# A change to a kernel

A Trainium2 kernel in raw Bass. Each change is traced through the code before it is run; then its result is given, and at the end why.

## The inputs

From the reference program:

~~~python
kernel_name = 'mk_audio_tower_d2_tok_audfeat256_r4_0c0dd4'
~~~

The reference program's inputs, by name, type and shape:

~~~text
x: float32 [64, 375, 16]
L0_tok_W: float32 [64, 256]
L0_tok_b: float32 [64]
L0_tok_gamma: float32 [64]
L0_tok_beta: float32 [64]
L0_attn_Wq: float32 [64, 64]
L0_attn_Wk: float32 [32, 64]
L0_attn_Wv: float32 [32, 64]
L0_attn_Wo: float32 [64, 64]
L0_ffn_gate_w: float32 [64, 8]
L0_ffn_gate_b: float32 [8]
L0_ffn_W1: float32 [8, 64, 128]
L0_ffn_b1: float32 [8, 128]
L0_ffn_W2: float32 [8, 128, 64]
L0_ffn_b2: float32 [8, 64]
L1_attn_x_mix: float32 [6, 64]
L1_attn_W_r: float32 [64, 64]
L1_attn_W_k: float32 [64, 64]
L1_attn_W_v: float32 [64, 64]
L1_attn_W_o: float32 [64, 64]
L1_attn_A_w: float32 [64, 64]
L1_attn_B_w: float32 [64, 64]
L1_attn_b_w: float32 [64]
L1_attn_A_a: float32 [64, 64]
L1_attn_B_a: float32 [64, 64]
L1_attn_b_a: float32 [64]
L1_attn_A_g: float32 [64, 128]
L1_attn_B_g: float32 [128, 64]
L1_attn_k_k: float32 [64]
L1_attn_k_a: float32 [64]
L1_attn_r_k: float32 [64]
L1_attn_gn_w: float32 [64]
L1_attn_gn_b: float32 [64]
L1_ffn_route_id: int32 [64]
L1_ffn_Wi: float32 [128, 64]
L1_ffn_bi: float32 [128]
L1_ffn_Wr: float32 [2, 16, 128, 128]
L1_ffn_br: float32 [2, 16, 128]
L1_ffn_Ws: float32 [2, 1, 128, 128]
L1_ffn_bs: float32 [2, 1, 128]
L1_ffn_Wo: float32 [64, 128]
L1_ffn_bo: float32 [64]
~~~

## The kernel

This version passes the check below. Parts that the changes do not touch are left out, as marked.

~~~python
import numpy as np
import concourse.bass as bass
from concourse import mybir
from contextlib import ExitStack
B, S_IN, F_IN = 64, 375, 16
PATCH, STRIDE, D = 16, 8, 64
T = (S_IN - PATCH) // STRIDE + 1
NH, NKV, HD = 8, 4, 8
E, HID = 8, 128
NR = 16
NL = 2
C = 4
PP = B // 2 // C
W = PP * T
LEVELS = (2, 4, 8, 16)
GT = 120
GROUPS_OF_TOKENS = W // GT
RT = 2 * GROUPS_OF_TOKENS
DECAY = -0.6065306597126334
SS_SCALE = 2.0 ** 20
NEG = -1.0e30
GROUPS = [
    [("tokA", 64), ("tokB", 64), ("mean", 128), ("cent", 128), ("vecs", 36)],
    [("wq", 128), ("wqr", 128), ("wk", 128), ("wkr", 128), ("wv", 2 * NKV * HD), ("cosq", T), ("sinq", T),
     ("cosk", T), ("sink", T), ("headmask", NH), ("identf", 128), ("wo", 128)],
    [("gw", 2 * E), ("gb", E), ("desc", E), ("b1", E), ("w1", E * HID), ("w2", E * D), ("b2", 128)],
    [("Wr", 128), ("Wk", 128), ("Wvf", 128), ("Aw", 128), ("Bw", 128), ("Aa", 128), ("Ba", 128),
     ("Ag", 128), ("Bg", 64), ("Wo", 128), ("reset", W), ("mask4", 4 * T), ("maskL", T), ("negm1", T),
     ("negm1T", T), ("eye2", 2 * T), ("levels", len(LEVELS) * 2 * T), ("row32", 1)],
    [("Wi", 128), ("Ws", NL * 128), ("WoT", 64), ("Rb", NL * 128)],
]
COL, GROUP_OF, N_CONST = {}, {}, 0
GROUP_RANGE = []
# ... lines 34 to 40 left out
VECS = ["tok_b", "gamma", "beta", "b_w", "b_a", "k_k", "k_a", "r_k", "gn_w", "gn_b", "bi", "bo",
        "eps_ln", "eps_gn", "zero", "ten_ln2", "mix0", "mix1", "mix2", "mix3", "mix4", "mix5", "eidx", "shared",
        "cw_mid", "cw_low", "rb_mid", "rb_low", "feat0", "feat1", "tok0", "tok1", "tok", "early0", "early1"]
H_, N_ = 0, W
def slot(i):
    return i * W
ATT_, Q_, KX_, PB_ = W, 5 * W, 6 * W, 14 * W
VD_ = PB_ + 1024
PT_ = VD_ + PP * 2 * NKV * 18
XT_ = PT_ + 1024
CH = T + 1
MIXED = ("wq", "wqr", "wk")
PH, HW = PP // 2, W // 2
CW_PARTS = ((0, 0, GT), (2, 0, GT), (1, 0, HW - GT), (1, HW - GT, GT))
HG = NH // 2
UNITS = PP // 2
HA = 4
M4_, L_, TT_, U_, Y_ = slot(11), slot(9), slot(3), slot(19), slot(3)
KR_ = slot(1)
X_, VT_, LT_, TB_, SA_ = ((slot(5), slot(7)), (slot(1), slot(17)), (slot(10), slot(15)),
                               (slot(5), slot(7)), (slot(5), slot(19)))
WG1_ = slot(19) + PP * D
ARENA = WG1_ + 2 * PP * 128
CW_ = slot(13) + 160
G_ = (slot(6), slot(17))
SEMS = """rb_steps r_steps g_steps cst0 cst1 cst2 cst3 cst4 cst_bf ids psum0 init oneka rb_split
r_id r_oh wsI wsum
tok_mm tok_y h0 ln_xc ln_sq ln_var ln_log ln_rs ln_out
q_mm q_mul q_sum k_mm k_mul k_sum kx_lo kx v_mm vd s_mm s_max s_sub s_exp pt_mm pt_ev pv_mm o_rec att
attT_mm attT wo_mm h1
gate_mm g_sub g_exp cw cwT_mm c_hi c_r c_mid cwT b2_mm b2_add
hid_mm gelu y_mm cwb_mm cwb y_mul acc
wmix delta xi xa xi_late rk_mm rk vw_mm vw aw_mm aw_aa aw_sg ab_mm ab g_hid g_sig gg_mm gg cs ep em kk0 kk_sq kk_mm kk_cl kk_ln kk_rs
kk bt0 bt tk kp kt kr1 krr krb bon0 bon_mm bon vt_mm vt vd_hi
m_mm m_ev lv1 tt1 ltb ttb lt32 sab x_mm x_ev t_mm t_ev u_mm u_ev y_mm2 y_ev z_mm z_ev w_mm sa o_mm o_ev
gn_a bonb gn_g ro_mm h3 f_mm f_relu r_mm r_relu fo_mm fo out_done""".split()
LNS = ["lt", "l1", "l2", "l3", "gn", "l4"]
SEMS += [f"x{c}" for c in range(C)] + [f"wg{l}_{c}" for l in range(NL) for c in range(C)]
LAG = 2
def schedule():
    order = []
    def stage(*steps):
        for name, i in steps:
            order.extend((name, i, c) for c in range(C))
    def norm(k):
        stage(("mean", k), ("var", k))
    stage(("tok", 0))
    norm(0)
# ... lines 89 to 107 left out
    order.append(("top2", 0, 0))
    stage(("hid", 0), ("hid", 1), ("cwT", 0), ("cw2", 0), ("b2", 0), ("cb", 0), ("y", 0))
    for i in range(1, E):
        stage(("cb", i))
# ... lines 112 to 130 left out
ORDER = schedule()
COUNT = {}
for _name, _i, _c in ORDER:
    COUNT[_name, _i, _c] = 1 + sum(1 for key in COUNT if key[0] == _name)
def audio_tower(nc, xT, consts, masks_bf, route, wr, out):
    fp32, bf16, i32 = mybir.dt.float32, mybir.dt.bfloat16, mybir.dt.int32
    ALU, ACT, AX = mybir.AluOpType, mybir.ActivationFunctionType, mybir.AxisListType
    ctx = ExitStack()
    with ctx:
        def sb(name, shape, dt):
            return ctx.enter_context(nc.sbuf_tensor(name, shape, dt))
        sem = {n: ctx.enter_context(nc.semaphore(n)) for n in SEMS}
        K = sb("K", [128, N_CONST], fp32)
        KB = sb("KB", [128, 128 + T + E * 128], bf16)
# ... lines 145 to 154 left out
        PS = ctx.enter_context(nc.psum_tensor("PS", [128, 2 * C, 512], fp32))
        def k(name, lo=0, hi=None, p0=0, p1=128):
            o, w = COL[name]
            return K[p0:p1, o + lo:o + (w if hi is None else hi)]
        def vec(name):
            o = COL["vecs"][0] + VECS.index(name)
            return K[:, o:o + 1]
        def a(c, off, n=W, p0=0, p1=128):
            return arena[p0:p1, c, off:off + n]
        def pair(ap, t=T):
            return ap.rearrange("q (p t) -> q p t", t=t)
        def bank(c, b, n=W, lo=0, p0=0, p1=128):
            return PS[p0:p1, 2 * c + b, lo:lo + n]
        def twin(c, lo=0):
            return PS[:, 2 * c:2 * c + 2, lo:lo + HW]
        def both(c, n=W):
            return PS[:, 2 * c:2 * c + 2, 0:n]
        def over_pairs(ap, n=PP):
            return ap.unsqueeze(1).broadcast_to([ap.shape[0], n, ap.shape[1]])
        def half(c, off, j, lo, n, rows=T):
            return arena[64 * j:64 * j + rows, c, off + lo:off + lo + n]
        def halves(ap):
            return ap.rearrange("q (b w) -> q b w", b=2)
        def to_bank(c, b, n, j, i, rows):
            return PS[64 * j:64 * j + rows, 2 * c + b, n * i:n * i + n]
        def kr(c):
            return a(c, KR_, 2 * W).rearrange("q (p u t) -> q p u t", u=2, t=T)
        def m2(c):
            return a(c, M4_, 4 * W).rearrange("q (p u t) -> q p u t", u=4, t=T)[:, :, 2, :]
        def values_of(c, hh):
            vd = a(c, VD_, PP * 2 * NKV * 18, 64 * hh, 64 * hh + 64).rearrange("q (x u) -> q x u", u=18)
            source = bank(c, 0, 512, 0, 64 * hh, 64 * hh + 64).rearrange("q (x d) -> q x d", d=HD)
            return vd[:, :, 9 * hh:9 * hh + HD], source
        def gate(r, n=C * RT * E):
            return a(0, slot(14) + C * RT * E * r, n)
        def part_bf(c, i):
            return a(c, slot(i), W // 2).bitcast(bf16)
        rtmp = a(0, ARENA - 4 * B, 4 * B, 0, 1).rearrange("q (r b) -> q r b", b=B)
        identb, maskb, selb = KB[:, 0:128], KB[:, 128:128 + T], KB[:, 128 + T:]
        LN_EXP = "natural_log_exp_and_others"
        NORM_SLOTS = {p: (slot(2), slot(3)) for p in LNS}
# ... lines 196 to 198 left out
        def _(sp):
            def load_consts(g):
                lo, hi = GROUP_RANGE[g]
                sp.dma_start(K[:, lo:hi], consts[:, lo:hi]).then_inc(sem[f"cst{g}"], 16)
            load_consts(0)
            for c in range(C):
                sp.dma_start(a(c, XT_, 2 * PP * CH), xT[:, c, :]).then_inc(sem[f"x{c}"], 16)
            sp.dma_start(rid[:], route[0:1, :]).then_inc(sem["ids"], 16)
            sp.dma_start(ridb[:], route[0:1, :].broadcast_to([3 * (NR + 1), B])).then_inc(sem["ids"], 16)
            load_consts(1)
            sp.dma_start(KB[:], masks_bf).then_inc(sem["cst_bf"], 16)
            for g in (4, 2, 3):
                load_consts(g)
            sp.wait_ge(sem["r_id"], 1)
            for l in range(NL):
                for c in range(C):
                    if l == 1:
                        sp.wait_ge(sem["h1"], c + 1)
                    for j in range(2):
                        for i in range(PP):
                            b = 32 * j + PP * c + i
                            e = sp.value_load(ride[0:1, b:b + 1], min_val=0, max_val=NR)
                            n = PP * j + i
                            dst = WG0[:, 2 * PP * c + n, :] if l == 0 else a(c, WG1_ + 128 * n, 128)
                            sp.dma_start(dst, wr[:, bass.ds(e * 128 + l * (NR + 1) * 128, 128)]).then_inc(
                                sem[f"wg{l}_{c}"], 16)
            for c in range(C):
                sp.wait_ge(sem["fo"], c + 1)
                sp.dma_start(out[:, c * W:(c + 1) * W], a(c, slot(6))).then_inc(sem["out_done"], 16)
            sp.wait_ge(sem["out_done"], 16 * C)
# ... lines 229 to 241 left out
            def shared_plus_identity():
                pool.wait_ge(sem["cst4"], 16)
                pool.wait_ge(sem["cst1"], 16)
                for l in range(NL):
                    ws = k("Ws", 128 * l, 128 * l + 128)
                    g.tensor_tensor(ws, ws, k("identf"), ALU.add).then_inc(sem["wsI"], 1)
            def add_shared(l, c):
                pool.wait_ge(sem["wsI"], l + 1)
                pool.wait_ge(sem[f"wg{l}_{c}"], 16 * 2 * PP)
                w = WG0[:, 2 * PP * c:2 * PP * (c + 1), :] if l == 0 else a(c, WG1_, 2 * PP * 128).rearrange(
                    "q (b n) -> q b n", n=128)
                shared = k("Ws", 128 * l, 128 * l + 128).unsqueeze(1).broadcast_to([128, 2 * PP, 128])
                g.tensor_tensor(w, w, shared, ALU.add).then_inc(sem["wsum"], 1)
# ... lines 255 to 304 left out
        def _(act):
            s = nc.scalar
            loaded = [None]
            def tables(name):
                if loaded[0] != name:
                    s.preload_act_table_set(name)
                    loaded[0] = name
            tables(LN_EXP)
            act.wait_ge(sem["cst0"], 16)
            for name, i, c in ORDER:
                n = COUNT[name, i, c]
                if name == "tok":
                    act.wait_ge(sem["tok_mm"], n)
                    s.activation(a(c, H_), bank(c, 0), ACT.Identity, bias=vec("tok_b")).then_inc(sem["tok_y"], 1)
                elif name == "mean":
                    sq = NORM_SLOTS[LNS[i]][1]
                    act.wait_ge(sem["ln_xc"], n)
                    if LNS[i] == "gn":
                        s.activation(a(c, sq), bank(c, 0), ACT.Square).then_inc(sem["ln_sq"], 1)
                    else:
                        s.activation(halves(a(c, sq)), twin(c), ACT.Square).then_inc(sem["ln_sq"], 1)
                elif name == "var":
                    sq = NORM_SLOTS[LNS[i]][1]
                    tables(LN_EXP)
                    act.wait_ge(sem["ln_var"], n)
                    if LNS[i] == "gn":
                        s.activation(a(c, sq), bank(c, 1), ACT.Ln, bias=vec("eps_gn")).then_inc(sem["ln_log"], 1)
                    else:
                        s.activation(halves(a(c, sq)), twin(c, HW), ACT.Ln, bias=vec("eps_ln")).then_inc(sem["ln_log"], 1)
                    act.wait_ge(sem["ln_log"], n)
                    s.activation(a(c, sq), a(c, sq), ACT.Exp, scale=-0.5).then_inc(sem["ln_rs"], 1)
                elif name == "kx":
                    act.wait_ge(sem["k_sum"], COUNT["k", 0, c])
# ... lines 338 to 363 left out
                elif name == "cwT":
                    act.wait_ge(sem["cwT_mm"], n)
                    s.copy(part_bf(c, 10), bank(c, 1)).then_inc(sem["c_hi"], 1)
                elif name == "cw2":
                    act.wait_ge(sem["c_r"], n)
                    s.copy(part_bf(c, 11), a(c, slot(5))).then_inc(sem["c_mid"], 1)
                elif name == "hid":
                    tables("gelu_and_others")
# ... lines 372 to 374 left out
                elif name == "cb":
                    act.wait_ge(sem["cwb_mm"], n)
                    s.copy(a(c, slot(8 + i % 2)), bank(c, 1)).then_inc(sem["cwb"], 1)
                elif name == "mixes":
# ... lines 379 to 386 left out
                elif name == "vw":
                    tables("sigmoid_and_others")
                    act.wait_ge(sem["vw_mm"], n)
                    s.copy(halves(a(c, slot(11))), twin(c))
                    s.activation(halves(a(c, slot(12))), twin(c, HW), ACT.Tanh).then_inc(sem["vw"], 1)
                    act.wait_ge(sem["kk0"], n)
                    s.activation(a(c, slot(4)), a(c, slot(3)), ACT.Square).then_inc(sem["kk_sq"], 1)
                elif name == "aw":
                    tables("sigmoid_and_others")
                    act.wait_ge(sem["aw_aa"], n)
                    s.activation(halves(a(c, slot(14))), twin(c, HW), ACT.Sigmoid, bias=vec("b_w")).then_inc(sem["aw_sg"], 1)
                elif name == "ab":
                    tables("sigmoid_and_others")
                    act.wait_ge(sem["ab_mm"], n)
                    s.activation(a(c, slot(15)), bank(c, 0), ACT.Sigmoid, bias=vec("b_a")).then_inc(sem["ab"], 1)
                elif name == "gh":
# ... lines 403 to 468 left out
        def _(dve):
# ... lines 470 to 503 left out
            def mixed_weights():
                dve.wait_ge(sem["cst3"], 16)
                dve.wait_ge(sem["q_mm"], C)
                dve.wait_ge(sem["k_mm"], C)
                for m, (name, u) in enumerate((("Wr", 0), ("Wk", 2), ("Aw", 1))):
                    v.tensor_scalar(k(MIXED[m]), k(name), vec(f"mix{u}"), None, ALU.mult).then_inc(sem["wmix"], 1)
            route_ids()
            small = RT * E
            for name, i, c in ORDER:
                n = COUNT[name, i, c]
                if name == "var":
                    out_, sq = NORM_SLOTS[LNS[i]]
                    dst = out_ if LNS[i] in ("lt", "gn") else N_
                    dve.wait_ge(sem["ln_rs"], n)
                    if LNS[i] == "gn":
                        v.tensor_tensor(a(c, dst), bank(c, 0), a(c, sq), ALU.mult).then_inc(sem["ln_out"], 1)
                    else:
                        v.tensor_tensor(halves(a(c, dst)), twin(c), halves(a(c, sq)), ALU.mult).then_inc(sem["ln_out"], 1)
                    if LNS[i] == "lt":
                        dve.wait_ge(sem["ln_out"], n)
# ... lines 524 to 538 left out
                elif name in ("q", "k"):
# ... lines 540 to 542 left out
                    dve.wait_ge(sem[f"{name}_mm"], n)
                    for to, lo, angle in ((d0, 0, f"cos{name}"), (d1, HW, f"sin{name}")):
                        last = v.tensor_tensor(
                            a(c, to).rearrange("q (b p t) -> q b p t", b=2, t=T),
                            twin(c, lo).rearrange("q b (p t) -> q b p t", t=T),
                            k(angle).unsqueeze(1).unsqueeze(1).broadcast_to([128, 2, PH, T]), ALU.mult)
                    last.then_inc(sem[f"{name}_mul"], 1)
# ... lines 550 to 583 left out
                    def step(instruction):
                        steps[0] += 1
                        instruction.then_inc(sem["g_steps"], 1)
                        dve.wait_ge(sem["g_steps"], steps[0])
                    def rows(r):
                        return gate(r).rearrange("q (r e) -> q r e", e=E)
                    def chunks(ap):
                        return ap.rearrange("q (c p e) -> q c p e", c=C, e=E)
                    def wide(ap):
                        return ap.unsqueeze(2).broadcast_to([128, C * RT, E])
# ... lines 594 to 617 left out
                        def thrice(r):
                            return gate(r)[:, cc * small:(cc + 1) * small].rearrange(
                                "q (p e) -> q p e", e=E).unsqueeze(2).broadcast_to([128, RT, 3, E])
                        v.tensor_tensor(a(cc, CW_, 3 * small).rearrange("q (p r e) -> q p r e", r=3, e=E), thrice(1),
                                        thrice(0), ALU.mult).then_inc(sem["cw"], 1)
                elif name == "cwT":
                    dve.wait_ge(sem["c_hi"], n)
                    v.scalar_tensor_tensor(out=a(c, slot(5)), in0=part_bf(c, 10), scalar=vec("cw_mid"), in1=bank(c, 1),
                                           op0=ALU.mult, op1=ALU.add).then_inc(sem["c_r"], 1)
                elif name == "cw2":
                    dve.wait_ge(sem["c_mid"], n)
                    v.scalar_tensor_tensor(out=part_bf(c, 12), in0=part_bf(c, 11), scalar=vec("cw_low"),
                                           in1=a(c, slot(5)), op0=ALU.mult, op1=ALU.add).then_inc(sem["cwT"], 1)
                elif name == "b2":
                    dve.wait_ge(sem["b2_mm"], n)
                    v.tensor_tensor(a(c, H_), a(c, H_), bank(c, 0), ALU.add).then_inc(sem["b2_add"], 1)
                elif name == "y":
# ... lines 635 to 646 left out
                elif name == "aw":
                    dve.wait_ge(sem["aw_mm"], n)
                    v.tensor_copy(halves(a(c, slot(13))), twin(c)).then_inc(sem["aw_aa"], 1)
                    dve.wait_ge(sem["aw_sg"], n)
# ... lines 651 to 664 left out
                elif name == "kk":
                    dve.wait_ge(sem["kk_mm"], n)
                    v.tensor_scalar(a(c, slot(4)), bank(c, 1), float(D), 1e-24, ALU.mult,
                                    ALU.max).then_inc(sem["kk_cl"], 1)
# ... lines 669 to 678 left out
                elif name == "bon":
                    dve.wait_ge(sem["bon_mm"], n)
                    v.scalar_tensor_tensor(out=a(c, slot(8)), in0=bank(c, 1), scalar=float(D), in1=a(c, slot(11)),
                                           op0=ALU.mult, op1=ALU.mult).then_inc(sem["bon"], 1)
                elif name == "m":
                    dve.wait_ge(sem["m_mm"], n)
                    src = PS[:, 2 * c:2 * c + 2, 0:10 * T].rearrange("q b (i u) -> q b i u", u=5 * T)
                    m4 = a(c, M4_ + i * 2 * W, 2 * W).rearrange("q (b i u) -> q b i u", b=2, u=4 * T)
                    lm = a(c, L_ + i * (W // 2), W // 2).rearrange("q (b i u) -> q b i u", b=2, u=T)
                    v.tensor_tensor(m4, src[:, :, :, 0:4 * T],
                                    k("mask4").unsqueeze(1).unsqueeze(1).broadcast_to([128, 2, 2, 4 * T]),
                                    ALU.mult)
                    v.tensor_tensor(lm, src[:, :, :, 4 * T:5 * T],
                                    k("maskL").unsqueeze(1).unsqueeze(1).broadcast_to([128, 2, 2, T]),
                                    ALU.mult).then_inc(sem["m_ev"], 1)
                elif name == "lx":
                    dve.wait_ge(sem["x_mm"], n)
                    x = a(c, X_[0], 2 * (X_[1] - X_[0])).rearrange("q (j w) -> q j w", j=2)[:, :, 0:W]
                    level = k("levels", 2 * i * T, 2 * (i + 1) * T).rearrange("q (j t) -> q j t", j=2)
                    v.tensor_tensor(x.rearrange("q j (p t) -> q j p t", t=T),
                                    pair(bank(c, 0)).unsqueeze(1).broadcast_to([128, 2, PP, T]),
                                    level.unsqueeze(2).broadcast_to([128, 2, PP, T]), ALU.mult).then_inc(sem["x_ev"], 1)
                elif name == "lt":
                    dve.wait_ge(sem["t_mm"], n)
                    if i < len(LEVELS) - 1:
                        tt = halves(a(c, TT_, 2 * W))
                        v.tensor_tensor(tt, tt, both(c), ALU.subtract).then_inc(sem["t_ev"], 1)
                    else:
                        tt = a(c, TT_, 2 * W).rearrange("q (p u t) -> q p u t", u=2, t=T)[:, :, 1, :]
                        v.tensor_tensor(tt, tt, pair(bank(c, 1)), ALU.subtract).then_inc(sem["t_ev"], 1)
                elif name == "w":
                    dve.wait_ge(sem["w_mm"], n)
                    v.tensor_tensor(a(c, Y_, 512), a(c, Y_, 512), bank(c, 1, 512), ALU.subtract).then_inc(sem["sa"], 1)
                    dve.wait_ge(sem["sa"], 2 * n - 1)
                    v.tensor_scalar(a(c, SA_[1], 512), a(c, Y_, 512), vec("tok1"), None, ALU.mult).then_inc(sem["sa"], 1)
                elif name == "ro":
                    dve.wait_ge(sem["ro_mm"], n)
                    v.tensor_tensor(a(c, H_), a(c, H_), bank(c, 0), ALU.add).then_inc(sem["h3"], 1)
                elif name == "fo":
                    dve.wait_ge(sem["fo_mm"], n)
                    v.scalar_tensor_tensor(out=a(c, slot(6)), in0=bank(c, 0), scalar=vec("bo"), in1=a(c, H_), op0=ALU.add,
                                           op1=ALU.add).then_inc(sem["fo"], 1)
        @block.tensor
        def _(pe):
            def mm(o, l, r, start=True, stop=True):
                return nc.tensor.matmul(o, l, r, start=start, stop=stop)
            def two_tiles(o, l, r, start=True, stop=True):
                for j in range(2):
                    last = mm(o[64 * j:64 * j + 64], l[:, 64 * j:64 * j + 64], r, start=start, stop=stop)
                return last
            def m4(c, p, u):
                return a(c, M4_ + (4 * p + u) * T, T)
            def tt(c, p, u):
                return a(c, TT_ + (2 * p + u) * T, T)
            def four_tiles(c, lo, l, src, start=True, stop=True):
                for row in range(2):
                    for col in range(2):
                        p0, p1 = 64 * row, 64 * row + 64
                        last = mm(bank(c, row, HW, lo, 64 * col, 64 * col + 64), l[p0:p1, p0:p1],
                                  a(c, src + HW * col, HW, p0, p1), start=start, stop=stop)
                return last
            def mixed(c, lo, l, m):
                four_tiles(c, lo, l, N_, stop=False)
                return four_tiles(c, lo, k(MIXED[m]), slot(2), start=False)
            def half_and_half(c, lo, l, src):
                for b in range(2):
                    last = two_tiles(bank(c, b, HW, lo), l, a(c, src + HW * b, HW))
                return last
            def turned(c, l, src0, src1):
                for b, src in ((0, src0), (1, src1)):
                    for j in range(2):
                        last = mm(bank(c, 0, HW, HW * b, 64 * j, 64 * j + 64), l, a(c, src + HW * j, HW))
                return last
            def at(p, j):
                return (j * PH + p % PH) * T
            pairs = [(i, j) for i in range(PP) for j in range(2)]
            quads = [(row, col) for row in range(2) for col in range(2)]
            pe.wait_ge(sem["psum0"], 1)
            pe.wait_ge(sem["cst0"], 16)
            for name, i, c in ORDER:
                n = COUNT[name, i, c]
                if name == "tok":
                    pe.wait_ge(sem[f"x{c}"], 16)
                    xt = a(c, XT_, 2 * PP * CH).rearrange("q (j p t) -> q j p t", j=2, t=CH)
                    for h in range(2):
                        to = bank(c, 0, W, 0, 64 * h, 64 * h + 64).rearrange("q (j p t) -> q j p t", j=2, t=T)
                        mm(to, k("tokA"), xt[:, :, PH * h:PH * h + PH, 0:T], stop=False)
                        last = mm(to, k("tokB"), xt[:, :, PH * h:PH * h + PH, 1:T + 1], start=False)
                    last.then_inc(sem["tok_mm"], 1)
                elif name == "mean":
                    ready = {"lt": ("tok_y", c + 1), "l1": ("h0", c + 1), "l2": ("h1", c + 1),
                             "l3": ("acc", COUNT["y", E - 1, c]), "gn": ("o_ev", c + 1), "l4": ("h3", c + 1)}[LNS[i]]
                    pe.wait_ge(sem[ready[0]], ready[1])
                    if LNS[i] == "gn":
                        two_tiles(bank(c, 0), k("cent"), a(c, slot(9))).then_inc(sem["ln_xc"], 1)
                    else:
                        four_tiles(c, 0, k("cent"), H_).then_inc(sem["ln_xc"], 1)
                elif name == "var":
                    pe.wait_ge(sem["ln_sq"], COUNT["mean", i, c])
                    sq = NORM_SLOTS[LNS[i]][1]
                    if LNS[i] == "gn":
                        two_tiles(bank(c, 1), k("mean"), a(c, sq)).then_inc(sem["ln_var"], 1)
                    else:
                        half_and_half(c, HW, k("mean"), sq).then_inc(sem["ln_var"], 1)
                elif name == "q":
                    if c == 0:
                        pe.wait_ge(sem["cst1"], 16)
                    pe.wait_ge(sem["ln_out"], COUNT["var", 1, c])
                    four_tiles(c, 0, k("wq"), N_)
                    four_tiles(c, HW, k("wqr"), N_).then_inc(sem["q_mm"], 1)
                elif name == "k":
                    pe.wait_ge(sem["q_mul"], n)
                    four_tiles(c, 0, k("wk"), N_)
                    four_tiles(c, HW, k("wkr"), N_).then_inc(sem["k_mm"], 1)
                elif name == "v":
                    pe.wait_ge(sem["k_mul"], n)
                    for p in range(PP):
                        for hh in range(2):
                            last = mm(PS[64 * hh:64 * hh + T, 2 * c, 64 * p:64 * p + 64], a(c, N_ + p * T, T), k("wv"))
                    last.then_inc(sem["v_mm"], 1)
                elif name == "s":
                    pe.wait_ge(sem["kx"], n)
                    if i == 0:
                        if c == 0:
                            pe.wait_ge(sem["cst_bf"], 16)
                        pe.wait_ge(sem["vd_hi"], c + 1)
                        pe.wait_ge(sem["q_sum"], COUNT["q", 0, c])
                        pe.wait_ge(sem["kx_lo"], COUNT["kx", 0, c])
                        pe.wait_ge(sem["vd"], c + 1)
                    else:
                        pe.wait_ge(sem["att"], COUNT["pv", i - 1, c])
                    for j, h in quads:
                        rows = 64 * j, 64 * j + 64
                        mm(PS[64 * h:64 * h + 64, 2 * c + j, 0:W].rearrange("q (h t) -> q h t", t=T),
                           identb[rows[0]:rows[1], rows[0]:rows[1]],
                           maskb[rows[0]:rows[1], :].unsqueeze(1).broadcast_to([64, NH, T]), stop=False)
                    for p in range(2):
                        for j, h in quads:
                            rows = 64 * j, 64 * j + 64
                            last = mm(PS[64 * h:64 * h + T, 2 * c + j, HG * T * p:HG * T * (p + 1)],
                                      a(c, Q_ + (2 * i + p) * T, T, *rows),
                                      a(c, KX_ + (2 * i + p) * W + HG * T * h, HG * T, *rows), start=False, stop=(p == 1))
# ... lines 821 to 827 left out
                elif name == "pv":
                    pe.wait_ge(sem["pt_ev"], COUNT["t", i, c])
                    for p in range(2):
                        pp = 2 * i + p
                        for g in range(NKV):
                            for j in range(2):
                                last = mm(bank(c, 1, 18, 64 * (NKV * p + g) + T, 64 * j, 64 * j + T),
                                          a(c, PT_ + 512 * j + 256 * p + 128 * (g % 2) + 64 * (g // 2), T, 0, 64 + T),
                                          a(c, VD_ + (((j * PH + pp % PH) * 2 + pp // PH) * NKV + g) * 18, 18, 0, 64 + T))
                    last.then_inc(sem["pv_mm"], 1)
                elif name == "attT":
                    pe.wait_ge(sem["att"], COUNT["pv", UNITS - 1, c])
                    for q in range(PH):
                        for j, h in quads:
                            p = PH * h + q
                            last = mm(bank(c, 0, T, at(p, j), 64 * h, 64 * h + 64), a(c, ATT_ + p * D, D),
                                      k("identf", 64 * j, 64 * j + T))
                    last.then_inc(sem["attT_mm"], 1)
                elif name == "wo":
                    pe.wait_ge(sem["attT"], n)
                    four_tiles(c, 0, k("wo"), slot(4)).then_inc(sem["wo_mm"], 1)
                elif name == "gate":
                    if c == 0:
                        pe.wait_ge(sem["cst2"], 16)
                    pe.wait_ge(sem["ln_out"], COUNT["var", 2, c])
                    for g in range(GROUPS_OF_TOKENS):
                        last = mm(bank(c, 0, 2 * E, 2 * E * g, 0, GT), a(c, N_ + GT * g, GT), k("gw"))
                    last.then_inc(sem["gate_mm"], 1)
                elif name == "cwT":
                    pe.wait_ge(sem["cw"], n)
                    pe.wait_ge(sem["gelu"], COUNT["hid", 1, c])
                    for g, lo, hi in CW_PARTS:
                        j, to = divmod(GT * g + lo, HW)
                        for h in range(2):
                            last = mm(bank(c, 1, hi - lo, HW * h + to, 64 * j, 64 * j + 3 * E),
                                      a(c, CW_ + 3 * E * (2 * g + h), 3 * E, 0, GT), k("identf", lo, hi, 0, GT))
                    last.then_inc(sem["cwT_mm"], 1)
                elif name == "b2":
                    pe.wait_ge(sem["c_r"], n)
                    two_tiles(bank(c, 0), k("b2"), a(c, slot(5))).then_inc(sem["b2_mm"], 1)
                elif name == "hid":
                    if i == 0:
                        pe.wait_ge(sem["g_steps"], 1)
                    elif i == 1:
                        pe.wait_ge(sem["gelu"], COUNT["hid", 0, c])
                    else:
                        pe.wait_ge(sem["y_mul"], COUNT["y", i - 2, c])
                        pe.wait_ge(sem["cwb"], COUNT["cb", i - 1, c])
                    for j in range(2):
                        last = mm(bank(c, j), k("w1", i * HID, i * HID + HID, 64 * j, 64 * j + 64), half(c, N_, j, 0, W, 64))
                    last.then_inc(sem["hid_mm"], 1)
                elif name == "cb":
                    if i == 0:
                        pe.wait_ge(sem["cwT"], n)
                    else:
                        pe.wait_ge(sem["cwb"], COUNT["cb", i - 1, c])
                    two_tiles(bank(c, 1), selb[:, i * 128:i * 128 + 128], part_bf(c, 12)).then_inc(sem["cwb_mm"], 1)
                elif name == "y":
                    if i == 0:
                        pe.wait_ge(sem["b2_add"], n)
                    pe.wait_ge(sem["gelu"], COUNT["hid", min(i + 1, E - 1), c])
                    if i == E - 1:
                        pe.wait_ge(sem["y_mul"], COUNT["y", i - 1, c])
                    turned(c, k("w2", i * D, i * D + D), G_[i % 2], G_[i % 2] + W).then_inc(sem["y_mm"], 1)
                elif name == "rk":
                    if c == 0:
                        pe.wait_ge(sem["cst3"], 16)
                        pe.wait_ge(sem["wmix"], 3)
                    pe.wait_ge(sem["delta"], n)
                    mixed(c, 0, k("Wr"), 0)
                    mixed(c, HW, k("Wk"), 1).then_inc(sem["rk_mm"], 1)
                elif name == "vw":
                    pe.wait_ge(sem["rk"], n)
                    pe.wait_ge(sem["xi"], n)
                    four_tiles(c, 0, k("Wvf"), slot(6))
                    mixed(c, HW, k("Aw"), 2).then_inc(sem["vw_mm"], 1)
                elif name == "aw":
                    pe.wait_ge(sem["xi_late"], n)
                    pe.wait_ge(sem["vw"], n)
                    four_tiles(c, 0, k("Aa"), slot(7))
                    half_and_half(c, HW, k("Bw"), slot(12)).then_inc(sem["aw_mm"], 1)
                elif name == "ab":
                    pe.wait_ge(sem["aw_sg"], n)
                    two_tiles(bank(c, 0), k("Ba"), a(c, slot(13))).then_inc(sem["ab_mm"], 1)
                elif name == "gh":
                    pe.wait_ge(sem["ab"], n)
                    pe.wait_ge(sem["aw_sg"], n)
                    for j in range(2):
                        last = mm(bank(c, j), k("Ag", 0, 128, 64 * j, 64 * j + 64), half(c, slot(8), j, 0, W, 64))
                    last.then_inc(sem["g_hid"], 1)
                elif name == "gg":
                    pe.wait_ge(sem["g_sig"], n)
                    turned(c, k("Bg"), slot(16), slot(17)).then_inc(sem["gg_mm"], 1)
                elif name == "kk":
                    pe.wait_ge(sem["kk_sq"], n)
                    two_tiles(bank(c, 1), k("mean"), a(c, slot(4))).then_inc(sem["kk_mm"], 1)
                elif name == "bon":
                    pe.wait_ge(sem["bon0"], n)
                    pe.wait_ge(sem["kk_cl"], n)
                    two_tiles(bank(c, 1), k("mean"), a(c, slot(8))).then_inc(sem["bon_mm"], 1)
                elif name == "m":
                    if i == 0:
                        for ready in ("bt", "kt", "krb", "kr1", "bon"):
                            pe.wait_ge(sem[ready], COUNT["kk", 0, c])
                    else:
                        pe.wait_ge(sem["m_ev"], COUNT["m", 0, c])
                    for q in range(PP // 2):
                        p = i * PP // 2 + q
                        for u in range(3):
                            for j in range(2):
                                kt, bt, kr1 = [half(c, at + p * T, j, 0, T, 64) for at in (slot(7), slot(5), KR_ + p * T)]
                                kr2 = half(c, KR_ + 2 * p * T, j, 0, 2 * T, 64)
                                l, r = [(kt, kr2), (bt, kr2), (kr1, bt)][u]
                                col = (q % 2) * 5 * T + 2 * T * u
                                last = mm(PS[64 * j:64 * j + T, 2 * c + q // 2, col:col + (1 if u == 2 else 2) * T], l, r)
                    last.then_inc(sem["m_mm"], 1)
                elif name == "vt":
                    pe.wait_ge(sem["m_ev"], COUNT["m", 1, c])
                    for p, j in pairs:
                        last = mm(to_bank(c, 0, D, j, p, T), a(c, slot(6) + at(p, j), T),
                                  k("Wvf", 64 * (p // PH), 64 * (p // PH) + 64))
                    last.then_inc(sem["vt_mm"], 1)
                elif name == "lx":
                    if i == 0:
                        pe.wait_ge(sem["tt1"], COUNT["m", 1, c])
                        pe.wait_ge(sem["ltb"], COUNT["m", 1, c])
                        pe.wait_ge(sem["vt"], COUNT["vt", 0, c])
                    else:
                        pe.wait_ge(sem["t_ev"], COUNT["lt", i - 1, c])
                    for p, j in pairs:
                        last = mm(to_bank(c, 0, T, j, p, T), a(c, LT_[j] + p * T, T), tt(c, p, 0))
                    last.then_inc(sem["x_mm"], 1)
                elif name == "lt":
                    pe.wait_ge(sem["x_ev"], n)
                    for p in range(PP):
                        if i < len(LEVELS) - 1:
                            lo = (p % 4) * 2 * T
                            for j in range(2):
                                last = mm(PS[64 * j:64 * j + T, 2 * c + p // 4, lo:lo + T], tt(c, p, 1),
                                          a(c, X_[j] + p * T, T))
                            for j in range(2):
                                last = mm(PS[64 * j:64 * j + T, 2 * c + p // 4, lo + T:lo + 2 * T],
                                          a(c, X_[j] + p * T, T), tt(c, p, 1))
                        else:
                            for j in range(2):
                                last = mm(to_bank(c, 1, T, j, p, T), a(c, X_[j] + p * T, T), tt(c, p, 1))
                    last.then_inc(sem["t_mm"], 1)
                elif name == "u":
                    pe.wait_ge(sem["t_ev"], COUNT["lt", len(LEVELS) - 1, c])
                    for p, j in pairs:
                        last = mm(to_bank(c, 0, D, j, p, T), m4(c, p, 0), a(c, VT_[j] + p * D, D))
                    last.then_inc(sem["u_mm"], 1)
                elif name == "y2":
                    pe.wait_ge(sem["ttb"], n)
                    pe.wait_ge(sem["u_ev"], n)
                    for p, j in pairs:
                        last = mm(to_bank(c, 1, D, j, p, T), a(c, TB_[j] + p * T, T), a(c, U_ + p * D, D))
                    last.then_inc(sem["y_mm2"], 1)
                elif name == "z":
                    pe.wait_ge(sem["lt32"], n)
                    pe.wait_ge(sem["y_ev"], n)
                    for p, j in pairs:
                        last = mm(to_bank(c, 0, D, j, p, T), a(c, LT_[j] + p * T, T), a(c, Y_ + p * D, D))
                    last.then_inc(sem["z_mm"], 1)
                elif name == "w":
                    pe.wait_ge(sem["z_ev"], n)
                    for p, j in pairs:
                        last = mm(to_bank(c, 1, D, j, p, T), a(c, TB_[j] + p * T, T), a(c, U_ + p * D, D))
                    last.then_inc(sem["w_mm"], 1)
                elif name == "o":
                    pe.wait_ge(sem["sab"], n)
                    pe.wait_ge(sem["sa"], 2 * n)
                    for p in range(PP):
                        for u in range(2):
                            for j in range(2):
                                last = mm(bank(c, 0, T, p * T, 64 * j, 64 * j + 64),
                                          a(c, (SA_, VT_)[u][j] + p * D, D), m4(c, p, (3, 1)[u]), start=(u == 0),
                                          stop=(u == 1))
                    last.then_inc(sem["o_mm"], 1)
                elif name == "ro":
                    pe.wait_ge(sem["gn_g"], n)
                    two_tiles(bank(c, 0), k("Wo"), a(c, slot(10))).then_inc(sem["ro_mm"], 1)
                elif name == "f":
                    if c == 0:
                        pe.wait_ge(sem["cst4"], 16)
                        pe.wait_ge(sem["r_oh"], 1)
                        pe.wait_ge(sem["rb_split"], 1)
                    pe.wait_ge(sem["ln_out"], COUNT["var", 5, c])
                    for j in range(2):
                        last = mm(bank(c, j), k("Wi", 0, 128, 64 * j, 64 * j + 64), half(c, N_, j, 0, W, 64))
                    last.then_inc(sem["f_mm"], 1)
                elif name == "r":
                    if i == 0:
                        pe.wait_ge(sem["f_relu"], c + 1)
                    else:
                        pe.wait_ge(sem["r_relu"], COUNT["r", 0, c])
                    pe.wait_ge(sem["wsum"], n)
                    src = slot(2 if i == 0 else 4)
                    for h in range(2):
                        mm(bank(c, h).rearrange("q (j p t) -> q j p t", j=2, t=T), rb_split[:, 1, 128 * i:128 * i + 128],
                           oneh.rearrange("q (j c p) -> q j c p", j=2, c=C)[:, :, c, PH * h:PH * h + PH].unsqueeze(3).broadcast_to(
                               [3 * (NR + 1), 2, PH, T]), stop=False)
                    for h in range(2):
                        for j in range(2):
                            for q in range(PH):
                                p = PH * h + q
                                b = PP * j + p
                                for lo in range(0, 128, 64):
                                    w = WG0[:, 2 * PP * c + b, lo:lo + 64] if i == 0 else a(c, WG1_ + 128 * b + lo, 64)
                                    last = mm(bank(c, h, T, at(p, j), lo, lo + 64), w, a(c, src + h * W + at(p, j), T),
                                              start=False, stop=(j == 1 and q == PH - 1))
                    last.then_inc(sem["r_mm"], 1)
                elif name == "fo":
                    pe.wait_ge(sem["r_relu"], COUNT["r", 1, c])
                    turned(c, k("WoT"), slot(2), slot(3)).then_inc(sem["fo_mm"], 1)
def shape_constants():
# ... lines 1044 to 1048 left out
    cos = np.tile(np.cos(emb).T, (2 * NH, 1)).astype(np.float32)
    sin = np.tile(np.sin(emb).T, (2 * NH, 1)).astype(np.float32)
    sign = np.tile(np.where(np.arange(HD) < HD // 2, -1.0, 1.0), 2 * NH)[:, None].astype(np.float32)
# ... lines 1052 to 1057 left out
    t = np.arange(T)[None, :]
    z["mean"] = ((q[:, None] // 64) == (q[None, :] // 64)) / float(D)
    z["cent"] = np.eye(128) - z["mean"]
    z["desc"] = np.tile(float(E) - np.arange(E)[None, :], (128, 1))
    z["reset"] = np.tile((np.arange(W) % T != 0)[None, :], (128, 1))
# ... lines 1063 to 1078 left out
def kernel(**inputs):
# ... lines 1080 to 1085 left out
    def bd(m):
        o = np.zeros((128, 2 * m.shape[1]), np.float32)
        o[:64, :m.shape[1]] = m
        o[64:, m.shape[1]:] = m
        return o
    def dup(m):
        return np.concatenate([m, m], 0)
# ... lines 1093 to 1096 left out
    cst.update(
        tokA=wt[:, :128].T, tokB=wt[:, 128:].T, wq=bd(wq.T), wqr=bd(wq[rot].T), wk=bd(wk.T), wkr=bd(wk[rot].T),
        wv=bd(inp["L0_attn_Wv"].T), wo=bd(inp["L0_attn_Wo"].T), gw=bd(inp["L0_ffn_gate_w"]),
        gb=np.tile(inp["L0_ffn_gate_b"][None], (128, 1)), b1=inp["L0_ffn_b1"].T,
        w1=dup(inp["L0_ffn_W1"].transpose(1, 0, 2).reshape(D, -1)),
        w2=inp["L0_ffn_W2"].transpose(1, 0, 2).reshape(HID, -1),
        Wr=bd(inp["L1_attn_W_r"]), Wk=bd(inp["L1_attn_W_k"]), Wvf=bd(inp["L1_attn_W_v"]),
        Aw=bd(inp["L1_attn_A_w"]), Bw=bd(inp["L1_attn_B_w"]), Aa=bd(inp["L1_attn_A_a"]), Ba=bd(inp["L1_attn_B_a"]),
        Ag=dup(inp["L1_attn_A_g"]), Bg=inp["L1_attn_B_g"], Wo=bd(inp["L1_attn_W_o"]),
        Wi=dup(inp["L1_ffn_Wi"].T), Ws=inp["L1_ffn_Ws"][:, 0].transpose(2, 0, 1).reshape(128, -1),
        WoT=inp["L1_ffn_Wo"].T)
    b2 = np.zeros((128, 128), np.float32)
    b2[0:E, 0:64] = inp["L0_ffn_b2"]
    b2[64:64 + E, 64:128] = inp["L0_ffn_b2"]
    rb = np.zeros((128, NL * 128), np.float32)
    for part in range(3):
        at = part * (NR + 1)
        rb[at:at + NR] = inp["L1_ffn_br"].transpose(1, 0, 2).reshape(NR, -1)
        rb[at + NR] = inp["L1_ffn_bs"][:, 0].reshape(-1)
    cst["b2"], cst["Rb"] = b2, rb
    vecs = np.zeros((128, 36), np.float32)
    cols = dict(tok_b=inp["L0_tok_b"], gamma=inp["L0_tok_gamma"], beta=inp["L0_tok_beta"], b_w=inp["L1_attn_b_w"],
# ... lines 1119 to 1128 left out
    row = np.arange(128)
# ... lines 1130 to 1152 left out
    args = [nc.dram_tensor(n, v.shape, _mybir.dt.from_np(v.dtype), kind="ExternalInput").ap() for n, v in arrays.items()]
    args.append(nc.dram_tensor("out", (128, C * W), _mybir.dt.float32, kind="ExternalOutput").ap())
# ... lines 1155 to 1159 left out
~~~

## The check

Each version is built for the chip and then run in the instruction-level simulator with its race detector on. The run must end, and the outputs must be finite and agree with the reference within bounds. A version can fail by a data race, a semaphore race, a deadlock, NaN or inf, wrong values, a read of memory that it has not written, or a refusal by the build. The simulator fills memory that was never written with NaN and refuses most reads of bytes that still belong to an earlier tile.

## Change 1, to the kernel above

~~~diff
--- before.py
+++ after.py
@@ -722,9 +722,9 @@
         def _(pe):
             def mm(o, l, r, start=True, stop=True):
                 return nc.tensor.matmul(o, l, r, start=start, stop=stop)
-            def two_tiles(o, l, r, start=True, stop=True):
-                for j in range(2):
-                    last = mm(o[64 * j:64 * j + 64], l[:, 64 * j:64 * j + 64], r, start=start, stop=stop)
+            def on_diagonal(o, l, r, start=True, stop=True):
+                for lo in range(0, 128, 64):
+                    last = mm(o[lo:lo + 64], l[lo:lo + 64, lo:lo + 64], r[lo:lo + 64], start=start, stop=stop)
                 return last
             def m4(c, p, u):
                 return a(c, M4_ + (4 * p + u) * T, T)
@@ -742,7 +742,7 @@
                 return four_tiles(c, lo, k(MIXED[m]), slot(2), start=False)
             def half_and_half(c, lo, l, src):
                 for b in range(2):
-                    last = two_tiles(bank(c, b, HW, lo), l, a(c, src + HW * b, HW))
+                    last = on_diagonal(bank(c, b, HW, lo), l, a(c, src + HW * b, HW))
                 return last
             def turned(c, l, src0, src1):
                 for b, src in ((0, src0), (1, src1)):
@@ -770,14 +770,14 @@
                              "l3": ("acc", COUNT["y", E - 1, c]), "gn": ("o_ev", c + 1), "l4": ("h3", c + 1)}[LNS[i]]
                     pe.wait_ge(sem[ready[0]], ready[1])
                     if LNS[i] == "gn":
-                        two_tiles(bank(c, 0), k("cent"), a(c, slot(9))).then_inc(sem["ln_xc"], 1)
+                        on_diagonal(bank(c, 0), k("cent"), a(c, slot(9))).then_inc(sem["ln_xc"], 1)
                     else:
                         four_tiles(c, 0, k("cent"), H_).then_inc(sem["ln_xc"], 1)
                 elif name == "var":
                     pe.wait_ge(sem["ln_sq"], COUNT["mean", i, c])
                     sq = NORM_SLOTS[LNS[i]][1]
                     if LNS[i] == "gn":
-                        two_tiles(bank(c, 1), k("mean"), a(c, sq)).then_inc(sem["ln_var"], 1)
+                        on_diagonal(bank(c, 1), k("mean"), a(c, sq)).then_inc(sem["ln_var"], 1)
                     else:
                         half_and_half(c, HW, k("mean"), sq).then_inc(sem["ln_var"], 1)
                 elif name == "q":
@@ -864,7 +864,7 @@
                     last.then_inc(sem["cwT_mm"], 1)
                 elif name == "b2":
                     pe.wait_ge(sem["c_r"], n)
-                    two_tiles(bank(c, 0), k("b2"), a(c, slot(5))).then_inc(sem["b2_mm"], 1)
+                    on_diagonal(bank(c, 0), k("b2"), a(c, slot(5))).then_inc(sem["b2_mm"], 1)
                 elif name == "hid":
                     if i == 0:
                         pe.wait_ge(sem["g_steps"], 1)
@@ -881,7 +881,7 @@
                         pe.wait_ge(sem["cwT"], n)
                     else:
                         pe.wait_ge(sem["cwb"], COUNT["cb", i - 1, c])
-                    two_tiles(bank(c, 1), selb[:, i * 128:i * 128 + 128], part_bf(c, 12)).then_inc(sem["cwb_mm"], 1)
+                    on_diagonal(bank(c, 1), selb[:, i * 128:i * 128 + 128], part_bf(c, 12)).then_inc(sem["cwb_mm"], 1)
                 elif name == "y":
                     if i == 0:
                         pe.wait_ge(sem["b2_add"], n)
@@ -908,7 +908,7 @@
                     half_and_half(c, HW, k("Bw"), slot(12)).then_inc(sem["aw_mm"], 1)
                 elif name == "ab":
                     pe.wait_ge(sem["aw_sg"], n)
-                    two_tiles(bank(c, 0), k("Ba"), a(c, slot(13))).then_inc(sem["ab_mm"], 1)
+                    on_diagonal(bank(c, 0), k("Ba"), a(c, slot(13))).then_inc(sem["ab_mm"], 1)
                 elif name == "gh":
                     pe.wait_ge(sem["ab"], n)
                     pe.wait_ge(sem["aw_sg"], n)
@@ -920,11 +920,11 @@
                     turned(c, k("Bg"), slot(16), slot(17)).then_inc(sem["gg_mm"], 1)
                 elif name == "kk":
                     pe.wait_ge(sem["kk_sq"], n)
-                    two_tiles(bank(c, 1), k("mean"), a(c, slot(4))).then_inc(sem["kk_mm"], 1)
+                    on_diagonal(bank(c, 1), k("mean"), a(c, slot(4))).then_inc(sem["kk_mm"], 1)
                 elif name == "bon":
                     pe.wait_ge(sem["bon0"], n)
                     pe.wait_ge(sem["kk_cl"], n)
-                    two_tiles(bank(c, 1), k("mean"), a(c, slot(8))).then_inc(sem["bon_mm"], 1)
+                    on_diagonal(bank(c, 1), k("mean"), a(c, slot(8))).then_inc(sem["bon_mm"], 1)
                 elif name == "m":
                     if i == 0:
                         for ready in ("bt", "kt", "krb", "kr1", "bon"):
@@ -1006,7 +1006,7 @@
                     last.then_inc(sem["o_mm"], 1)
                 elif name == "ro":
                     pe.wait_ge(sem["gn_g"], n)
-                    two_tiles(bank(c, 0), k("Wo"), a(c, slot(10))).then_inc(sem["ro_mm"], 1)
+                    on_diagonal(bank(c, 0), k("Wo"), a(c, slot(10))).then_inc(sem["ro_mm"], 1)
                 elif name == "f":
                     if c == 0:
                         pe.wait_ge(sem["cst4"], 16)
~~~

### Trace

1. The diff, hunk by hunk.
- Hunk 1: `two_tiles` becomes `on_diagonal`. The output slice is the same, `o[lo:lo + 64]`. The stationary operand goes from `l[:, 64j:64j+64]` (128 rows) to `l[lo:lo+64, lo:lo+64]` (64 rows). The moving operand goes from `r` (128 partitions) to `r[lo:lo+64]`.
- Hunk 2: `half_and_half` calls it on `bank(c, b, HW, lo)`. This reaches "var" (non-gn, weight `mean`) and "aw" (weight `Bw`).
- Hunk 3: gn "mean" into `bank(c, 0)` with `cent`; gn "var" into `bank(c, 1)` with `mean`.
- Hunk 4: "b2", `bank(c, 0)`, `k("b2")`, `slot(5)`.
- Hunk 5: "cb", `bank(c, 1)`, `selb`, `part_bf(c, 12)`.
- Hunk 6: "ab", `bank(c, 0)`, `Ba`, `slot(13)`.
- Hunk 7: "kk" and "bon", `bank(c, 1)`, `mean`.
- Hunk 8: "ro", `bank(c, 0)`, `Wo`, `slot(10)`.
No semaphore, wait, count or allocation is altered.

2. Sizes. T = (375 − 16)//8 + 1 = 45; PP = 64//2//4 = 8; W = 360; HW = 180; C = 4. `PS` is [128, 8, 512] fp32, so index `2c + b` is one 2 KiB bank. Chunk c owns banks 2c and 2c+1.

3. Are the values kept? Old form: `out[64j+m] = Σ over k in 0..127 of l[k, 64j+m]·r[k]`. New form sums only k in `lo..lo+63`. The two agree when the off-diagonal 64×64 blocks of `l` are zero.
- `z["mean"] = ((q[:, None] // 64) == (q[None, :] // 64)) / float(D)` is nonzero only where row and column are in one 64-block.
- `z["cent"] = np.eye(128) - z["mean"]` is block diagonal as a difference of two such matrices.
- `Bw`, `Ba`, `Wo` come from `bd`, which fills `o[:64, :m.shape[1]]` and `o[64:, m.shape[1]:]`. Each has width 128 in `GROUPS`, so `m.shape[1]` is 64 and the blocks sit on the diagonal.
- `b2[0:E, 0:64]` and `b2[64:64 + E, 64:128]` are the only nonzero parts.
- `selb` is filled in lines left out, so its structure is not established here.
For the five printed weight definitions the arithmetic is unchanged.

4. Are the operands legal? Trip lo = 0: `l[0:64, 0:64]`, `r[0:64]`, output partitions 0–63. Trip lo = 64: `l[64:128, 64:128]`, `r[64:128]`, output partitions 64–127. K is 64 on both operands and they start on the same partition. The Trainium skill, "TensorE: Matmul & The Clock Gate", states that the tile's row comes from where `lhsT` and `rhs` start in SBUF and its column from where the output starts in PSUM, at 0, 32, 64 or 96. Starts of 0 and 64 fit. N is 180 or 360 fp32, at most 1440 bytes, inside one bank. No refusal arises from shape.

5. Are new bytes read? Each new operand is a subset of what the old call read, and no read moved relative to its wait. An unwritten read cannot come from this change.

6. Which array tiles do the two matmuls occupy? Before, both had K = 128 from partition 0. They were one row tile and two column tiles (0 and 64). After, the first is at row 0, column 0, and the second at row 64, column 64. They are different row tiles. Both write through the same `o`, so both write the same bank.

7. May two row tiles write one bank together? The Trainium skill, "PSUM — Partial Sum Buffer", gives AWS's tiling rule. Different column tiles may use one bank at once on disjoint partitions. Different row tiles may not access the same bank at the same time, and software has to synchronise them. The old form met the first sentence. The new form falls under the second.

8. Does anything separate the pair? `on_diagonal` issues the two `mm` calls back to back. There is no `wait_ge` between them, and `then_inc` is on `last` only. The TensorE page cited in step 4 says matmuls start and end in program order. It also says matmuls on distinct row groups run concurrently, starting about 4 ns apart. Queue order therefore leaves the two writes overlapping in time.

9. One point weighs against the suspicion. The first write covers quadrants 0–1 (partitions 0–63) and the second covers quadrants 2–3. The measured collision in the PSUM page is for row tiles in one bank × quadrant, and these two share no quadrant. The stated row-tile rule, however, is by bank, with the disjoint-partition allowance given only to column tiles. The printed TensorE code is built around the by-bank form:
- `four_tiles` writes `bank(c, row, ...)`, so row tile 0 goes to bank 2c and row tile 64 to bank 2c+1.
- "hid", "gh" and "f" send operands from partitions `64 * j` to `bank(c, j)`.
- "s" sends rows `64 * j` to bank `2 * c + j`.
The step "m" does write `PS[64 * j:..., 2 * c + q // 2, ...]` from operands `half(c, ..., j, ..., 64)`. That is the same diagonal arrangement in one bank, inside the passing version. It weakens the suspicion: rows 0 and 64 into disjoint partitions of one bank, back to back, already pass the check. Step 7's conclusion therefore holds only for the by-bank reading, and the list above does not cover all of the printed code.

10. The "m" loop by hand: q = 0, u = 0. With j = 0, `kt` and `kr2` sit on partitions 0–63, the output is partitions 0–44 of bank 2c, columns 0–89. With j = 1, the operands sit on 64–127, the output is partitions 64–108 of bank 2c, same columns. No wait lies between them. These are row tiles 0 and 64 on quadrants 0–1 and 2–3 of one bank, exactly the geometry of `on_diagonal`. Collision in this check thus goes by bank × quadrant, as the measured rule has it, and the pair inside one call is disjoint by quadrant.

11. Neighbouring calls: can different row tiles meet in one bank × quadrant?
- `half_and_half` in "var": b = 0 writes bank 2c, b = 1 writes bank 2c+1. Earlier writes to those banks came from "mean", and `pe.wait_ge(sem["ln_sq"], ...)` follows their completion.
- "aw": `four_tiles(c, 0, k("Aa"), slot(7))` is followed at once by `half_and_half(c, HW, ...)`. `four_tiles` writes bank 2c from row 0 (quadrants 0–3) and then bank 2c+1 from row 64 (quadrants 0–1, then 2–3). `on_diagonal` then writes bank 2c partitions 0–63 from row 0, bank 2c partitions 64–127 from row 64, bank 2c+1 partitions 0–63 from row 0, and bank 2c+1 partitions 64–127 from row 64.
- Bank 2c, quadrants 2–3 is written by (row 0, col 64) and, with no semaphore between, by (row 64, col 64). Bank 2c+1, quadrants 0–1 is written by (row 64, col 0) and then (row 0, col 0). All are 64×64 tiles of one tiling mode. The waits `xi_late` and `vw` come before both calls. Before the change the second group was K = 128, spanning both row groups, so it could not run beside them.
- "b2", "ab", "ro", "kk", "bon", "cb" and the gn steps each begin with a wait and are single calls.

12. Weighing. Values, shapes and reads hold on the printed lines, with `selb` unseen. The pair within a call is quadrant-disjoint. In "aw", different row tiles write one bank × quadrant at different columns with only queue order between them, for every chunk from c = 0. The forecast is a PSUM bank conflict reported as a data race there.

Verdict before the run: it fails with a data race (chance of passing: 17 in 100).

### Result

The version failed with a data race.

~~~text
PsumBankConflict: PSUM bank conflict (core 0): PE WRITE(PS) and the earlier PE WRITE(PS) both use PSUM bank 0, partitions 64-95, and nothing orders them: the earlier instruction is PE instruction #1350 and engine PE is only synchronized with PE instructions through #1324. PSUM collision: two Tensor Engine matmuls from different row tiles (stationary operands at SBUF partitions 0 and 64, tiling mode 64x64) write the same PSUM bank quadrant (partitions 64-127 and 64-127) without ordering. The PE array runs different row tiles of one tiling mode concurrently; on trn2 this is NRT error 1004 (PSUM_COLLISION) at 4 or more fp32 columns per matmul and silently wrong sums at 1-2 columns.
Prior Instruction I-5275 :  PE Matmult out=[dt.float32@PS_set+262144:[[4096, 64], [1, 180]]] in=[dt.float32@arena_set+2700:[[37600, 64], [1, 180]], dt.float32@K_set+3784:[[6190, 64], [1, 64]]] start_tensor_calc=True stop_tensor_calc=True tile_size=(64, 64) tile_position=(0, 64) 
Current Instruction I-5279 :  PE Matmult out=[dt.float32@PS_set+262324:[[4096, 64], [1, 180]]] in=[dt.float32@arena_set+2410720:[[37600, 64], [1, 180]], dt.float32@K_set+399880:[[6190, 64], [1, 64]]] start_tensor_calc=True stop_tensor_calc=True tile_size=(64, 64) tile_position=(64, 64) 
~~~

## Trying a fix

Step 11 found this in "aw": I-5275, tile (0, 64), is the `Aa` write to bank 0; I-5279, tile (64, 64), the `Bw` write 180 columns on. A repair must complete `Aa` before `Bw`; with no semaphore free, finished `tok_mm` can serve.

~~~diff
--- before.py
+++ after.py
@@ -905,5 +905,6 @@
                     pe.wait_ge(sem["xi_late"], n)
                     pe.wait_ge(sem["vw"], n)
-                    four_tiles(c, 0, k("Aa"), slot(7))
+                    four_tiles(c, 0, k("Aa"), slot(7)).then_inc(sem["tok_mm"], 1)
+                    pe.wait_ge(sem["tok_mm"], C + n)
                     half_and_half(c, HW, k("Bw"), slot(12)).then_inc(sem["aw_mm"], 1)
                 elif name == "ab":
~~~

The increment sits on the last `Aa` matmul, and matmuls complete in order, so the wait covers all four before `Bw` starts. "tok" leaves `tok_mm` at C = 4, and "aw" comes long after the ScalarE waits on it, so each wait for C + n counts exactly its own increment. The risks are an unseen use of `tok_mm` and off-diagonal entries in the left-out `selb`; both look unlikely. Chance of passing: 89 in 100.

The patched version passed the check.

The run confirms that completing `Aa` before `Bw` cures the collision (not run on a chip); the overlap between these two groups is given up. Two wordings do not hold. "must" is too strong: the 128-row `Bw` form of the kernel above passed without that wait. For "no semaphore free" the print has the names in `SEMS`, all held, but not the limit. "counts exactly its own increment" is false: `C + n` counts C from "tok" and n from "aw".

## Why change 1 failed

The deciding rule comes from the message and agrees with the Trainium skill, "PSUM — Partial Sum Buffer": different row tiles of one tiling mode run concurrently and collide when they write one bank × quadrant with nothing ordering the writes. In the passing kernel `two_tiles` used 128-row operands from partition 0, so no second 64×64 row tile entered that quadrant. The collision is an error on the chip too: the page gives it for widths such as these writes have.

The trace in hindsight. Step 11 decided it. One count is false: step 3 speaks of five printed weight definitions, but it lists six (`mean`, `cent`, `Bw`, `Ba`, `Wo`, `b2`), and its conclusion holds for all six. Step 10 inferred the bank × quadrant reading from the passing "m" loop; the message and the patched version, which keeps `on_diagonal` everywhere, confirm it for the checker. Whether diagonal row tiles in one bank are safe on a chip is not run. The second pair of step 11, bank 2c+1 quadrants 0–1, is not reported; the patched version's wait orders it too. Step 3 left `selb` open because its lines are omitted; the pass with `on_diagonal` in "cb" shows that the outputs stay within the check's bounds with it.

To carry over. When a change narrows a matmul's contraction from 128 rows to smaller row tiles, list row tile, bank and quadrant for it and for the neighbouring matmuls that no wait for completion separates from it. Unordered writes from two different row tiles of one tiling mode into one bank × quadrant collide even at disjoint columns.
